# A change to a kernel

A Trainium2 kernel in raw Bass. Each change is traced through the code before it is run; then its result is given, and at the end why.

## The kernel

This version passes the check below.

~~~python
import concourse.bass as bass
import numpy as np
from concourse import mybir
from contextlib import ExitStack
P = 128
BATCH = 2048
TILES = BATCH // P
D = 128
TABLES = 26
SLOTS = TABLES + 1
PAD = 32
NG = SLOTS - 1
HALF = SLOTS // 2
PAIRS = SLOTS * (SLOTS - 1) // 2
N1, N2 = 512, 256
C1 = N1 // P
PARTS = 2
GATHERED = 16
HOT = TABLES - GATHERED
FOUR = 4
BLOCKS = P // PAD
TILE_COLUMNS = BLOCKS * GATHERED // FOUR
BOTTOM_SLOT = GATHERED
ROWS = 128
RING = 5
TURNED = 2
SHARING = 2
KEPT = 17
STAGES = 5
ONEHOTS = 6
BOTTOMS = 6
PIECE_MAX = 4
BITE = 2
GROUPS_PER_BANK = 16
CHUNKS = [min(P, PAIRS - P * c) for c in range(-(-PAIRS // P))]
TAKEN = [8, 9, 9, 10, 9, 10, 9]
GROUPS = len(TAKEN)
STARTS = [sum(TAKEN[:n]) for n in range(GROUPS + 1)]
GROUP_OF = [n for n in range(GROUPS) for _ in range(TAKEN[n])]
WIDE = PAD * max(TAKEN)
UNITS = BLOCKS * TILES
LAST = UNITS - 2 * BLOCKS
THIRD = 2
FIRST = [HOT * n for n in range(GROUPS + 1)]
ORDER = [list(range(HOT)) if n < 2 else list(range(HOT))[::-1] for n in range(GROUPS)]
LOOKUPS = [(n, u) for n in range(GROUPS) for u in ORDER[n]]
LEAD = 5
HEAD_TURNS = {2: 0, 4: 1, 5: 2, 7: 3, 8: 4}
TURN_FROM, TURN_TO = 12, UNITS - BLOCKS
BY_DMA = list(range(TURN_FROM, TURN_TO))
DIRECT = [n for n in range(UNITS) if n not in BY_DMA]
NTH = {n: k for order in (DIRECT, BY_DMA) for k, n in enumerate(order)}
JOBS = [(2 * m, 2 * m + 1) for m in range(TILES // 2 - 1)] + [(TILES - 2,), (TILES - 1,)]
JOB_OF = {t: (g, tiles.index(t)) for g, tiles in enumerate(JOBS) for t in tiles}
def fold_rows(k):
    ends = [0] + [-(-(HALF + P * (c + 1)) // NG) for c in range(len(CHUNKS) - 1)] + [HALF + 1]
    return ends[k], ends[k + 1]
def pieces(chunks, most):
    return list(range(0, chunks, most)) + [chunks]
def kept(begin, end):
    out = []
    while begin < end:
        stop = min(end, (begin // KEPT + 1) * KEPT)
        out.append((begin, stop, slice(begin % KEPT, begin % KEPT + stop - begin)))
        begin = stop
    return out
def pick(rows):
    order = sorted(range(TABLES), key=lambda f: (rows[f], f))
    return order[:HOT], sorted(order[HOT:])
def features(hot, gathered):
    return [1 + f for f in gathered] + [0] + [1 + f for f in hot]
def pair_row(a, b):
    f, g = min(a, b), max(a, b)
    return f * SLOTS - f * (f + 1) // 2 + g - f - 1
def folded_pairs():
    out = []
    for e in range(HALF, HALF + PAIRS):
        r, c = e // NG, e % NG
        if c >= HALF - r:
            out.append((HALF - r, c + 1))
        else:
            out.append((HALF + r, HALF + 1 + r + c))
    return out
def build(nc, table, rows_in, hot_ids, hot_tables, bottom_t, w1, b1, w2, row_vecs, out):
    fp32, fp32r, i16, i32 = mybir.dt.float32, mybir.dt.float32r, mybir.dt.int16, mybir.dt.int32
    ALU = mybir.AluOpType
    ACT = mybir.ActivationFunctionType
    HC = [t.shape[1] // D for t in hot_tables]
    HC_MAX = max(HC)
    PIECE = [pieces(c, PIECE_MAX) for c in HC]
    BITES = [pieces(c, BITE) for c in HC]
    FIRST_PIECE = [sum(len(p) - 1 for p in PIECE[:u]) for u in range(HOT + 1)]
    PIECE_OF = [(u, h) for u in range(HOT) for h in range(len(PIECE[u]) - 1)]
    ASKED = [(i, u, h) for i, (n, u) in enumerate(LOOKUPS) for h in range(len(BITES[u]) - 1)]
    FIRST_ASKED = [sum(1 for i, u, h in ASKED if LOOKUPS[i][0] < n) for n in range(GROUPS)]
    ASKED_AT = {(i, h): p for p, (i, u, h) in enumerate(ASKED)}
    PRODUCTS = [[PARTS * sum(HC[u] for u in order[:k]) for k in range(len(order) + 1)] for order in ORDER]
    with ExitStack() as ctx:
        def sb(name, shape, dt=fp32):
            return ctx.enter_context(nc.sbuf_tensor(name, shape, dt))
        def ps(name, shape, dt=fp32):
            return ctx.enter_context(nc.psum_tensor(name, shape, dt))
        def sem(name):
            return ctx.enter_context(nc.semaphore(name))
        ident = sb("ident", [P, P])
        rows_sb = sb("rows_sb", [P, (TILES + 1) * TILE_COLUMNS], i32)
        idx = rows_sb[:, TILE_COLUMNS:(TILES + 1) * TILE_COLUMNS]
        X = sb("X", [P, RING, BLOCKS, D])
        planes = sb("planes", [P, TURNED, BLOCKS, 2, D], i16)
        turned = sb("turned", [P, TURNED, 2 * BLOCKS, P], i16)
        XT = sb("XT", [P, KEPT, PAD, SLOTS])
        ids_wide = sb("ids_wide", [ROWS, HOT, WIDE], i16)
        row_number = sb("row_number", [P, HC_MAX], i16)
        row_value = sb("row_value", [P, HC_MAX])
        minus_number = sb("minus_number", [P, HC_MAX], i16)
        minus_value = sb("minus_value", [P, HC_MAX])
        stage_sb = sb("stage_sb", [ROWS, STAGES * PIECE_MAX * D])
        stage = [stage_sb[:, PIECE_MAX * D * s:PIECE_MAX * D * (s + 1)] for s in range(STAGES)]
        tab = [sb(f"tab{u}", [ROWS, PARTS, HC[u] * D], fp32r) for u in range(HOT)]
        onehot = [sb(f"onehot{s}", [ROWS, BITE, WIDE], fp32r) for s in range(ONEHOTS)]
        bottomT = sb("bottomT", [P, BOTTOMS, P])
        Z = sb("Z", [P, NG, PAD])
        folded = sb("folded", [P, HALF + 1, NG])
        fill_mask = sb("fill_mask", [P, HALF - 1, HALF - 1])
        w1_sb = sb("w1_sb", [P, len(CHUNKS) + 1, N1])
        w2_sb = sb("w2_sb", [P, C1, N2])
        b1_sb = sb("b1_sb", [P, C1])
        vec_sb = sb("vec_sb", [P, 2, N2])
        h1T = stage_sb[:, 0:C1 * 2 * P].rearrange("p (c s) -> p c s", c=C1)
        zt_at = [C1 * 2 * P + len(CHUNKS) * 2 * P * s for s in range(3)]
        ZT = [stage_sb[:, zt_at[s]:zt_at[s + 1]].rearrange("p (c t s) -> p c t s", t=2, s=P) for s in range(2)]
        h2 = sb("h2", [P, N2])
        y = sb("y", [P, TILES])
        distance = turned[:].rearrange("p s k r -> p (s k r)").bitcast(fp32)[:, 0:WIDE]
        xt_ps = ps("xt_ps", [P, 512])
        gram_ps = ps("gram_ps", [P, 2, 512])
        hot_ps = [ps(f"hot_ps{b}", [P, 512]) for b in range(2)]
        zt_ps = ps("zt_ps", [P, 512])
        h2_ps = ps("h2_ps", [P, 512])
        h1_ps = ps("h1_ps", [P, 512])
        rows_head_in = sem("rows_head_in")
        rows_loaded = sem("rows_loaded")
        idx_head_ready = sem("idx_head_ready")
        idx_ready = sem("idx_ready")
        gathered = [sem(f"gathered{g}") for g in range(RING)]
        ids_first_in = sem("ids_first_in")
        ids_low_in = sem("ids_low_in")
        ids_high_in = sem("ids_high_in")
        stage_in = [sem(f"stage_in{s}") for s in range(STAGES)]
        bottom_in = [sem(f"bottom_in{s}") for s in range(BOTTOMS // 2)]
        w1_in = sem("w1_in")
        w2_in = sem("w2_in")
        b1_in = sem("b1_in")
        vecs_in = sem("vecs_in")
        ident_zero = sem("ident_zero")
        ident_ready = sem("ident_ready")
        mask_ones = sem("mask_ones")
        mask_ready = sem("mask_ready")
        rows_counted = sem("rows_counted")
        row_values = sem("row_values")
        minus_counted = sem("minus_counted")
        minus_values = sem("minus_values")
        distance_ready = sem("distance_ready")
        onehot_shared = sem("onehot_shared")
        pads_zero = sem("pads_zero")
        zt_pads_zero = sem("zt_pads_zero")
        part0 = sem("part0")
        part1 = sem("part1")
        onehot_ready = sem("onehot_ready")
        piece_used = sem("piece_used")
        hot_full = sem("hot_full")
        hot_placed = sem("hot_placed")
        bottom_placed = sem("bottom_placed")
        planes_ready = sem("planes_ready")
        xt_full = sem("xt_full")
        turned_in = [sem(f"turned_in{s}") for s in range(TURNED)]
        xt_moved = sem("xt_moved")
        gram_full = sem("gram_full")
        z_ready = sem("z_ready")
        last_copied = sem("last_copied")
        last_folded = sem("last_folded")
        last_turned = sem("last_turned")
        last_moved = sem("last_moved")
        folded_high = sem("folded_high")
        folded_all = sem("folded_all")
        zt_full = sem("zt_full")
        zt_moved = sem("zt_moved")
        h1_full = sem("h1_full")
        h1_moved = sem("h1_moved")
        h2_full = sem("h2_full")
        h2_moved = sem("h2_moved")
        prod_done = sem("prod_done")
        y_out = sem("y_out")
        block = ctx.enter_context(nc.Block())
        def wait(eng, s, value):
            if value > 0:
                eng.wait_ge(s, value)
        def hot_bank(i):
            if i < FIRST[THIRD]:
                return hot_ps[i % 2]
            return (hot_ps[0], hot_ps[1], xt_ps)[(i - FIRST[THIRD]) % 3]
        def width(n):
            return PAD * TAKEN[n]
        def last_bank(c):
            return (zt_ps, gram_ps[:, 0, :], gram_ps[:, 1, :])[c]
        def h1_bank(g, c):
            if g < len(JOBS) - 1:
                return h1_ps[:, 2 * P * (c % 2):2 * P * (c % 2) + P * len(JOBS[g])]
            return (h1_ps, hot_ps[0], hot_ps[1], xt_ps)[c][:, 0:P]
        def slice_of(b):
            n = GROUP_OF[b] + 1
            if n == GROUPS:
                return n, 0, 0
            at = b - STARTS[n - 1]
            return n, PRODUCTS[n][-1] * at // TAKEN[n - 1], PRODUCTS[n][-1] * (at + 1) // TAKEN[n - 1]
        def ended(b):
            n, low, high = slice_of(b)
            return [FIRST[n] + k for k in range(HOT) if low < PRODUCTS[n % GROUPS][k + 1] <= high]
        def placed_in(b):
            early = STARTS[GROUP_OF[b] + 2] - KEPT if GROUP_OF[b] + 2 <= GROUPS else 0
            if b < early:
                return []
            if b == early:
                return [i for k in range(STARTS[GROUP_OF[b]], b + 1) for i in ended(k)]
            return ended(b)
        def pieces_ended(b):
            n, low, high = slice_of(b)
            return [ASKED_AT[FIRST[n] + k, h] for k, u in enumerate(ORDER[n % GROUPS]) for h in range(len(BITES[u]) - 1)
                    if low < PRODUCTS[n % GROUPS][k] + PARTS * BITES[u][h + 1] <= high]
        def is_shared(p):
            i, u, h = ASKED[p]
            return LOOKUPS[i][0] < SHARING and h == 1 and i > 0
        def shared_until(p):
            return sum(1 for k in range(p) if is_shared(k))
        def is_last(p):
            i, u, h = ASKED[p]
            return h == len(BITES[u]) - 2
        def asked_of(q):
            u, k = PIECE_OF[q]
            return [ASKED_AT[u, h] for h in range(len(BITES[u]) - 1) if PIECE[u][k] <= BITES[u][h] < PIECE[u][k + 1]]
        def wait_bottom(eng, t):
            eng.wait_ge(bottom_in[t // 2 % 3], 16 * (t // BOTTOMS + 1))
        @block.sync
        def _(sp):
            LOW = HOT // 2
            def turn(n):
                k = NTH[n]
                if k == 0:
                    sp.wait_ge(onehot_shared, shared_until(len(ASKED)))
                sp.wait_ge(planes_ready, k + 1)
                if k >= TURNED:
                    sp.wait_ge(xt_moved, BY_DMA[k - TURNED] + 1)
                sp.dma_start_transpose(turned[:, k % TURNED, :, :], planes[:, k % TURNED, :, :, :].rearrange("p k h d -> p (k h d)")
                                       ).then_inc(turned_in[k % TURNED], 16)
            def load_low_ids(n):
                sp.wait_ge(onehot_ready, ASKED_AT[FIRST[n - 1] + LOW, 0])
                if n <= SHARING:
                    sp.wait_ge(onehot_shared, shared_until(ASKED_AT[FIRST[n - 1] + LOW, 0]))
                sp.dma_start(ids_wide[:, 0:LOW, 0:width(n)],
                             hot_ids[n:n + 1, 0:LOW, 0:width(n)].to_broadcast([ROWS, LOW, width(n)])
                             ).then_inc(ids_low_in, 16)
            def load_high_ids(n):
                wait(sp, onehot_ready, ASKED_AT[FIRST[n], 0])
                if 0 < n <= SHARING:
                    sp.wait_ge(onehot_shared, shared_until(ASKED_AT[FIRST[n], 0]))
                sp.dma_start(ids_wide[:, LOW:HOT, 0:width(n)],
                             hot_ids[n:n + 1, LOW:HOT, 0:width(n)].to_broadcast([ROWS, HOT - LOW, width(n)])
                             ).then_inc(ids_high_in, 16)
            def load_piece(q):
                u, h = PIECE_OF[q]
                begin, end = PIECE[u][h], PIECE[u][h + 1]
                wait(sp, part1, q - STAGES + 1)
                sp.dma_start(stage[q % STAGES][:, 0:D * (end - begin)], hot_tables[u][:, D * begin:D * end]
                             ).then_inc(stage_in[q % STAGES], 16)
            def load_bottom(k):
                slot = k % (BOTTOMS // 2)
                if k >= BOTTOMS // 2:
                    sp.wait_ge(h1_full, C1 * (k - BOTTOMS // 2 + 1))
                    sp.wait_ge(bottom_placed, 2 * (k - BOTTOMS // 2 + 1))
                sp.dma_start(bottomT[:, 2 * slot:2 * slot + 2, :], bottom_t[:, 2 * k:2 * k + 2, :]
                             ).then_inc(bottom_in[slot], 16)
            sp.dma_start(rows_sb[:, 0:2 * TILE_COLUMNS], rows_in[:, 0:2 * TILE_COLUMNS]).then_inc(rows_head_in, 16)
            for q in range(STAGES):
                load_piece(q)
            sp.dma_start(rows_sb[:, 2 * TILE_COLUMNS:], rows_in[:, 2 * TILE_COLUMNS:]).then_inc(rows_loaded, 16)
            load_high_ids(0)
            for q in range(STAGES, FIRST_PIECE[HOT]):
                load_piece(q)
            sp.dma_start(b1_sb[:], b1).then_inc(b1_in, 16)
            load_bottom(0)
            load_low_ids(1)
            load_high_ids(1)
            load_bottom(1)
            load_bottom(2)
            sp.dma_start(w1_sb[:], w1).then_inc(w1_in, 16)
            sp.dma_start(w2_sb[:], w2).then_inc(w2_in, 16)
            sp.dma_start(vec_sb[:], row_vecs.to_broadcast([P, 2, N2])).then_inc(vecs_in, 16)
            for b in range(min(STARTS[1], TURN_FROM - LEAD), LAST):
                n = GROUP_OF[b]
                if b == STARTS[n] and n + 1 < GROUPS:
                    load_low_ids(n + 1)
                if b + LEAD in BY_DMA:
                    turn(b + LEAD)
                if b == STARTS[n] + 2 and n + 1 < GROUPS:
                    load_high_ids(n + 1)
                k = b // (2 * BLOCKS) + 1
                if b % (2 * BLOCKS) == 3 and BOTTOMS // 2 <= k < TILES // 2:
                    load_bottom(k)
            sp.wait_ge(prod_done, TILES)
            sp.dma_start(out, y[:]).then_inc(y_out, 16)
            sp.wait_ge(y_out, 16)
        @block.gpsimd
        def _(pool):
            pool.memset(ident[:], 0.0).then_inc(ident_zero, 1)
            pool.wait_ge(ident_zero, 1)
            pool.affine_select(out=ident[:], in_=ident[:], compare_op=ALU.not_equal, fill=1.0, base=0,
                               pattern=[[-1, P]], channel_multiplier=1).then_inc(ident_ready, 1)
            pool.iota(row_number[:], pattern=[[ROWS, HC_MAX]], base=0, channel_multiplier=1
                      ).then_inc(rows_counted, 1)
            pool.iota(minus_number[:], pattern=[[-ROWS, HC_MAX]], base=0, channel_multiplier=-1
                      ).then_inc(minus_counted, 1)
            pool.memset(fill_mask[:], 1.0).then_inc(mask_ones, 1)
            pool.wait_ge(mask_ones, 1)
            pool.affine_select(out=fill_mask[:], in_=fill_mask[:], compare_op=ALU.is_ge, fill=0.0,
                               base=HALF - 2, pattern=[[-1, HALF - 1], [-1, HALF - 1]], channel_multiplier=0
                               ).then_inc(mask_ready, 1)
            pool.wait_ge(idx_head_ready, 1)
            for n in range(UNITS):
                if n == BLOCKS:
                    pool.wait_ge(idx_ready, 1)
                before = n - RING
                if before >= 0 and before in BY_DMA:
                    pool.wait_ge(planes_ready, NTH[before] + 1)
                elif before >= 0:
                    pool.wait_ge(xt_full, NTH[before] + 1)
                for k in range(FOUR):
                    column = FOUR * n + k
                    pool.indirect_dma_start(X[:, n % RING, k, :], None, table,
                                            bass.IndirectOffsetOnAxis(idx[:, column:column + 1], 0)
                                            ).then_inc(gathered[n % RING], 16)
        @block.tensor
        def _(pe):
            def transposes(n):
                if n not in DIRECT:
                    return
                pe.wait_ge(gathered[n % RING], 16 * FOUR * (n // RING + 1))
                if NTH[n] > 0:
                    pe.wait_ge(xt_moved, DIRECT[NTH[n] - 1] + 1)
                for k in range(FOUR):
                    mm = pe.transpose(xt_ps[:, P * k:P * (k + 1)], X[:, n % RING, k, :], ident[:])
                mm.then_inc(xt_full, 1)
            def gram(b, count=1):
                t, j = b // BLOCKS, b % BLOCKS
                n = GROUP_OF[b + count - 1]
                if b == 0:
                    pe.wait_ge(pads_zero, 1)
                pe.wait_ge(xt_moved, b + count)
                if STARTS[n] in range(b, b + count):
                    pe.wait_ge(hot_placed, FIRST[n + 1])
                if j == 0:
                    pe.wait_ge(bottom_placed, t + 1)
                    wait(pe, z_ready, t)
                for pos in range(PAD * j, PAD * (j + count)):
                    group, q = pos // 4, pos % 4
                    at = NG * (group % GROUPS_PER_BANK)
                    sample = XT[:, (BLOCKS * t + pos // PAD) % KEPT, pos % PAD, :]
                    mm = pe.matmul(gram_ps[PAD * q:PAD * q + SLOTS, group // GROUPS_PER_BANK, at:at + NG],
                                   sample, sample[:, 1:SLOTS], start=True, stop=True)
                mm.then_inc(gram_full, count)
            def lookups(n, begin, end):
                for at in range(begin, end):
                    k = sum(1 for p in PRODUCTS[n][1:] if p <= at)
                    i, u = FIRST[n] + k, ORDER[n][k]
                    c, part = (at - PRODUCTS[n][k]) // PARTS, (at - PRODUCTS[n][k]) % PARTS
                    if at == PRODUCTS[n][k]:
                        wait(pe, hot_placed, i - (1 if i < FIRST[THIRD] + 2 else 2))
                    h = sum(1 for begin in BITES[u][1:] if begin <= c)
                    p = ASKED_AT[i, h]
                    if part == 0 and c == BITES[u][h]:
                        if n == 0 and c in PIECE[u]:
                            pe.wait_ge(part0, FIRST_PIECE[u] + PIECE[u].index(c) + 1)
                            pe.wait_ge(part1, FIRST_PIECE[u] + PIECE[u].index(c) + 1)
                        pe.wait_ge(onehot_ready, p + 1)
                        if is_shared(p):
                            pe.wait_ge(onehot_shared, shared_until(p + 1))
                    mm = pe.matmul(hot_bank(i)[:, 0:width(n)], tab[u][:, part, D * c:D * (c + 1)],
                                   onehot[p % ONEHOTS][:, c - BITES[u][h], 0:width(n)],
                                   start=(c == 0 and part == 0), stop=(c == HC[u] - 1 and part == PARTS - 1))
                    if at + 1 == PRODUCTS[n][k + 1]:
                        mm.then_inc(hot_full, 1)
                    elif part == PARTS - 1 and c + 1 == BITES[u][h + 1]:
                        mm.then_inc(piece_used, 1)
            def z_transposes(t):
                if t == 0:
                    pe.wait_ge(zt_pads_zero, 1)
                pe.wait_ge(folded_all, t + 1)
                wait(pe, zt_moved, t)
                pairs = folded[:].rearrange("p r c -> p (r c)")[:, HALF:HALF + PAIRS]
                for c, k in enumerate(CHUNKS):
                    mm = pe.transpose(zt_ps[0:k, P * c:P * (c + 1)], pairs[:, P * c:P * c + k], ident[:])
                mm.then_inc(zt_full, 1)
            def layer1(g, c):
                tiles = JOBS[g]
                count = len(tiles)
                if c == 0:
                    if g == 0:
                        pe.wait_ge(w1_in, 16)
                    pe.wait_ge(zt_moved, tiles[-1] + 1)
                    wait_bottom(pe, tiles[0])
                if c % 2 == 0:
                    wait(pe, h1_moved, C1 * g + c)
                bottom = tiles[0] % BOTTOMS
                pe.matmul(h1_bank(g, c), w1_sb[:, len(CHUNKS), P * c:P * (c + 1)],
                          bottomT[:, bottom:bottom + count, :], start=True, stop=False)
                for j, k in enumerate(CHUNKS):
                    mm = pe.matmul(h1_bank(g, c), w1_sb[0:k, j, P * c:P * (c + 1)],
                                   ZT[g % 2][0:k, j, 0:count, :], start=False, stop=(j == len(CHUNKS) - 1))
                mm.then_inc(h1_full, 1)
            def bottoms_last(begin, end):
                g = len(JOBS) - 1
                wait_bottom(pe, TILES - 1)
                pe.wait_ge(h1_moved, C1 * g)
                pe.wait_ge(hot_placed, len(LOOKUPS))
                if end == C1:
                    pe.wait_ge(xt_moved, UNITS)
                for c in range(begin, end):
                    pe.matmul(h1_bank(g, c), w1_sb[:, len(CHUNKS), P * c:P * (c + 1)],
                              bottomT[:, (TILES - 1) % BOTTOMS, :], start=True, stop=False)
            def z_transpose_last(c):
                k = CHUNKS[c]
                pe.wait_ge(last_folded, c + 1)
                if c == 0:
                    pe.wait_ge(zt_moved, TILES - 1)
                pairs = folded[:].rearrange("p r c -> p (r c)")[:, HALF:HALF + PAIRS]
                pe.transpose(last_bank(c)[0:k, 0:P], pairs[:, P * c:P * c + k], ident[:]).then_inc(last_turned, 1)
            def layer1_last(c, j):
                g = len(JOBS) - 1
                k = CHUNKS[j]
                if c == 0:
                    pe.wait_ge(last_moved, j + 1)
                mm = pe.matmul(h1_bank(g, c), w1_sb[0:k, j, P * c:P * (c + 1)], ZT[g % 2][0:k, j, 0, :],
                               start=False, stop=(j == len(CHUNKS) - 1))
                if j == len(CHUNKS) - 1:
                    mm.then_inc(h1_full, 1)
            def layer2(t, begin=0, end=C1):
                g = JOB_OF[t][0]
                if t == 0:
                    pe.wait_ge(w2_in, 16)
                if begin == 0:
                    wait(pe, h2_moved, t)
                for c in range(begin, end):
                    pe.wait_ge(h1_moved, C1 * g + c + 1)
                    mm = pe.matmul(h2_ps[:, 0:N2], h1T[:, c, P * (t % 2):P * (t % 2 + 1)], w2_sb[:, c, :],
                                   start=(c == 0), stop=(c == C1 - 1))
                if end == C1:
                    mm.then_inc(h2_full, 1)
            def mlp(t, j):
                g = t // 2 - 1
                if j == 1 and t > 0:
                    z_transposes(t - 1)
                if g >= 0:
                    if t % 2 == 0 and j >= 2:
                        layer1(g, j - 2)
                    if t % 2 == 1 and j < 2:
                        layer1(g, j + 2)
                    if t % 2 == 1 and j >= 2:
                        layer2(2 * g + j - 2)
            def half_tile(b):
                t, j = b // BLOCKS, b % BLOCKS
                lookups(*slice_of(b))
                if b + LEAD < TURN_FROM:
                    transposes(b + LEAD)
                lookups(*slice_of(b + 1))
                gram(b, 2)
                mlp(t, j)
                mlp(t, j + 1)
                if b + 1 + LEAD < TURN_FROM:
                    transposes(b + 1 + LEAD)
            def last_blocks():
                b, t = LAST, TILES - 2
                pe.wait_ge(hot_placed, 1 + max(i for i in range(len(LOOKUPS)) if hot_bank(i) is xt_ps))
                gram(b, 2)
                z_transposes(t - 1)
                transposes(b + 4)
                layer1(len(JOBS) - 3, 0)
                layer1(len(JOBS) - 3, 1)
                gram(b + 2, 2)
                transposes(b + 5)
                layer1(len(JOBS) - 3, 2)
                layer1(len(JOBS) - 3, 3)
                layer2(t - 2)
                layer2(t - 1)
                b, t = LAST + BLOCKS, TILES - 1
                gram(b)
                z_transposes(t - 1)
                transposes(b + 2)
                layer1(len(JOBS) - 2, 0)
                layer1(len(JOBS) - 2, 1)
                gram(b + 1)
                layer1(len(JOBS) - 2, 2)
                layer1(len(JOBS) - 2, 3)
                transposes(b + 3)
                gram(b + 2)
                bottoms_last(0, C1 - 1)
                gram(b + 3)
                layer2(t - 1, 0, C1 - 1)
                z_transpose_last(0)
                layer2(t - 1, C1 - 1, C1)
                z_transpose_last(1)
                bottoms_last(C1 - 1, C1)
                for c in range(C1):
                    layer1_last(c, 0)
                z_transpose_last(2)
                for c in range(C1):
                    for j in range(1, len(CHUNKS)):
                        layer1_last(c, j)
                layer2(t)
            pe.wait_ge(ident_ready, 1)
            for u in range(HOT):
                lookups(0, PRODUCTS[0][u], PRODUCTS[0][u + 1])
                if u in HEAD_TURNS:
                    transposes(HEAD_TURNS[u])
            for b in range(0, LAST, 2):
                half_tile(b)
            last_blocks()
        def move_direct(eng, copy, b):
            eng.wait_ge(xt_full, NTH[b] + 1)
            wait(eng, gram_full, b - KEPT + 1)
            copy(XT[:, b % KEPT, :, 0:GATHERED].rearrange("d s (k f) -> d s k f", f=FOUR),
                 xt_ps[:].rearrange("d (k s f) -> d s k f", s=PAD, f=FOUR)).then_inc(xt_moved, 1)
        def move_turned(eng, copy, b):
            slot = NTH[b] % TURNED
            words = XT[:].bitcast(i16).rearrange("d b s (f h) -> d b s f h", h=2)
            eng.wait_ge(turned_in[slot], 16 * (NTH[b] // TURNED + 1))
            wait(eng, gram_full, b - KEPT + 1)
            for h in range(2):
                moved = copy(words[:, b % KEPT, :, 0:GATHERED, h].rearrange("d s (k f) -> d s k f", f=FOUR),
                             turned[:, slot, h::2, :].rearrange("d k (s f) -> d s k f", f=FOUR))
            moved.then_inc(xt_moved, 1)
        @block.vector
        def _(dve):
            def one_hot(p):
                if p >= len(ASKED):
                    return
                i, u, h = ASKED[p]
                n = LOOKUPS[i][0]
                if p == 0:
                    dve.wait_ge(ids_first_in, 16)
                k = i - FIRST[n]
                if h == 0 and k == (1 if n == 0 else 0):
                    dve.wait_ge(ids_low_in, 16 * (n + 1))
                if k == HOT // 2 and h == 0:
                    dve.wait_ge(ids_high_in, 16 * (n + 1))
                before = p - ONEHOTS
                if before >= 0 and is_last(before):
                    dve.wait_ge(hot_full, ASKED[before][0] + 1)
                elif before >= 0:
                    dve.wait_ge(piece_used, sum(1 for k in range(before + 1) if not is_last(k)))
                for c in range(BITES[u][h], BITES[u][h + 1] - (1 if is_shared(p) else 0)):
                    compared = dve.tensor_scalar(onehot[p % ONEHOTS][:, c - BITES[u][h], 0:width(n)],
                                                 ids_wide[:, k, 0:width(n)], row_value[:, c:c + 1], None, ALU.is_equal)
                compared.then_inc(onehot_ready, 1)
            def z_transpose(t):
                dve.wait_ge(gram_full, BLOCKS * (t + 1))
                wait(dve, folded_all, t)
                dve.transpose(Z[:].rearrange("p g (b m) -> p g b m", b=2),
                              gram_ps[:, :, 0:NG * GROUPS_PER_BANK].rearrange("p b (m g) -> p g b m", g=NG)
                              ).then_inc(z_ready, 1)
            def fold(t):
                dve.wait_ge(z_ready, t + 1)
                wait(dve, zt_full, t)
                dve.tensor_copy(folded[:], Z[:, :, HALF::-1].rearrange("p g f -> p f g")).then_inc(folded_high, 1)
                dve.wait_ge(folded_high, t + 1)
                first = PAD * (HALF - 1) + HALF + 1 + PAD + 1
                low = Z[:].rearrange("p g f -> p (g f)")[:, first:first + (PAD + 1) * (HALF - 1)]
                dve.copy_predicated(folded[:, 1:HALF, 0:HALF - 1], fill_mask[:].bitcast(i32),
                                    low.rearrange("p (r c) -> p r c", c=PAD + 1)[:, :, 0:HALF - 1]
                                    ).then_inc(folded_all, 1)
            def fold_last(k):
                begin, end = fold_rows(k)
                if k == 0:
                    dve.wait_ge(z_ready, TILES)
                    dve.wait_ge(zt_full, TILES - 1)
                dve.tensor_copy(folded[:, begin:end, :],
                                Z[:, :, HALF::-1].rearrange("p g f -> p f g")[:, begin:end, :]).then_inc(last_copied, 1)
                dve.wait_ge(last_copied, k + 1)
                first = PAD * (HALF - 1) + HALF + 1 + PAD + 1
                low = Z[:].rearrange("p g f -> p (g f)")[:, first:first + (PAD + 1) * (HALF - 1)]
                low = low.rearrange("p (r c) -> p r c", c=PAD + 1)
                r, e = max(begin, 1), min(end, HALF)
                dve.copy_predicated(folded[:, r:e, 0:HALF - 1], fill_mask[:, r - 1:e - 1, :].bitcast(i32),
                                    low[:, r - 1:e - 1, 0:HALF - 1]).then_inc(last_folded, 1)
            def move_zt(t):
                g, at = JOB_OF[t]
                dve.wait_ge(zt_full, t + 1)
                if t == 0:
                    dve.wait_ge(part1, FIRST_PIECE[HOT])
                wait(dve, h1_full, C1 * (g - 1))
                dve.tensor_copy(ZT[g % 2][:, :, at, :],
                                zt_ps[:, 0:len(CHUNKS) * P].rearrange("p (c s) -> p c s", s=P)).then_inc(zt_moved, 1)
            def layer3(t):
                if t == 0:
                    dve.wait_ge(vecs_in, 16)
                dve.wait_ge(h2_full, t + 1)
                wait(dve, prod_done, t)
                dve.tensor_tensor(h2[:], h2_ps[:, 0:N2], vec_sb[:, 0, :], ALU.add).then_inc(h2_moved, 1)
                dve.wait_ge(h2_moved, t + 1)
                dve.scalar_tensor_tensor(h2[:], h2[:], 0.0, vec_sb[:, 1, :], ALU.max, ALU.mult,
                                         accum_out=y[:, t:t + 1]).then_inc(prod_done, 1)
            def split_second(q):
                u, h = PIECE_OF[q]
                at = slice(D * PIECE[u][h], D * PIECE[u][h + 1])
                dve.wait_ge(part0, q + 1)
                dve.tensor_tensor(tab[u][:, 1, at], stage[q % STAGES][:, 0:at.stop - at.start], tab[u][:, 0, at],
                                  ALU.subtract).then_inc(part1, 1)
            def step(b):
                t, j = b // BLOCKS, b % BLOCKS
                if j == 0 and t > 0:
                    z_transpose(t - 1)
                if j == 2 and 0 < t < TILES - 2:
                    move_zt(t - 1)
                freed = pieces_ended(b)
                for p in freed[:1]:
                    one_hot(p + ONEHOTS)
                if 3 <= t < TILES - 2 and t % 2 == 1 and j == 3:
                    layer3(t - 3)
                for p in freed[1:]:
                    one_hot(p + ONEHOTS)
                if j == 0 and t > 0:
                    fold(t - 1)
                if t >= 4 and t % 2 == 0 and j == 0:
                    if t == TILES - 2:
                        move_zt(t - 1)
                    layer3(t - 3)
                if t == TILES - 2 and j == 2:
                    layer3(t - 2)
                if t == TILES - 1 and j == 0:
                    move_zt(t - 1)
                    layer3(t - 2)
            chunks = idx.rearrange("p (t c) -> p t c", t=TILES)
            starts = rows_sb[:, 0:TILE_COLUMNS].rearrange("p (t c) -> p t c", t=1)
            dve.wait_ge(rows_head_in, 16)
            dve.tensor_tensor(chunks[:, 0:1, :], chunks[:, 0:1, :], starts, ALU.add).then_inc(idx_head_ready, 1)
            dve.wait_ge(rows_counted, 1)
            dve.tensor_copy(row_value[:], row_number[:]).then_inc(row_values, 1)
            dve.wait_ge(minus_counted, 1)
            dve.tensor_copy(minus_value[:], minus_number[:]).then_inc(minus_values, 1)
            dve.wait_ge(row_values, 1)
            for q in range(FIRST_PIECE[HOT]):
                if q == FIRST_PIECE[1]:
                    dve.wait_ge(rows_loaded, 16)
                    dve.tensor_tensor(chunks[:, 1:, :], chunks[:, 1:, :],
                                      starts.to_broadcast([P, TILES - 1, TILE_COLUMNS]), ALU.add).then_inc(idx_ready, 1)
                for p in asked_of(q):
                    one_hot(p)
                split_second(q)
            dve.memset(gram_ps[:], 0.0).then_inc(pads_zero, 1)
            dve.wait_ge(mask_ready, 1)
            for p in range(FIRST_ASKED[1], FIRST_ASKED[1] + ONEHOTS):
                one_hot(p)
            for b in range(TILES * BLOCKS):
                step(b)
            z_transpose(TILES - 1)
            for k in range(len(CHUNKS)):
                fold_last(k)
            layer3(TILES - 2)
            layer3(TILES - 1)
        @block.scalar
        def _(act):
            def move(n):
                if n in DIRECT:
                    move_direct(act, nc.scalar.copy, n)
                else:
                    move_turned(act, nc.scalar.copy, n)
            def split_words(n):
                if n not in BY_DMA:
                    return
                k = NTH[n]
                act.wait_ge(gathered[n % RING], 16 * FOUR * (n // RING + 1))
                if k >= TURNED:
                    act.wait_ge(turned_in[k % TURNED], 16 * (k // TURNED))
                act.copy(planes[:, k % TURNED, :, :, :],
                         X[:, n % RING, :, :].bitcast(i16).rearrange("p k (d h) -> p k h d", h=2)
                         ).then_inc(planes_ready, 1)
            def place_hot(i):
                n, u = LOOKUPS[i]
                act.wait_ge(hot_full, i + 1)
                wait(act, gram_full, STARTS[n + 1] - KEPT)
                for begin, end, at in kept(STARTS[n], STARTS[n + 1]):
                    columns = slice(PAD * (begin - STARTS[n]), PAD * (end - STARTS[n]))
                    placed = act.copy(XT[:, at, :, BOTTOM_SLOT + 1 + u],
                                      hot_bank(i)[:, columns].rearrange("d (b s) -> d b s", s=PAD))
                placed.then_inc(hot_placed, 1)
            def place_bottom(t):
                if t == TILES:
                    return
                wait(act, gram_full, BLOCKS * (t + 1) - KEPT)
                wait_bottom(act, t)
                bottoms = bottomT[:, t % BOTTOMS, :].rearrange("d (q g) -> d g q", q=4)
                for begin, end, at in kept(BLOCKS * t, BLOCKS * (t + 1)):
                    rows = slice(PAD // 4 * (begin - BLOCKS * t), PAD // 4 * (end - BLOCKS * t))
                    placed = act.copy(XT[:, at, :, BOTTOM_SLOT].rearrange("d b (g q) -> d (b g) q", q=4), bottoms[:, rows, :])
                placed.then_inc(bottom_placed, 1)
            def relu(g, c):
                tiles = JOBS[g]
                act.wait_ge(h1_full, C1 * g + (c + 1 if g == len(JOBS) - 1 else c - c % 2 + 2))
                if c == 0:
                    wait(act, h2_full, tiles[0] if len(tiles) == 2 else tiles[0] - 1)
                if g == 0 and c == 0:
                    act.wait_ge(part1, FIRST_PIECE[HOT])
                at = P * (tiles[0] % 2)
                act.activation(h1T[:, c, at:at + P * len(tiles)], h1_bank(g, c), ACT.Relu,
                               bias=b1_sb[:, c:c + 1]).then_inc(h1_moved, 1)
            def split_first(q):
                u, h = PIECE_OF[q]
                at = slice(D * PIECE[u][h], D * PIECE[u][h + 1])
                act.wait_ge(stage_in[q % STAGES], 16 * (q // STAGES + 1))
                act.copy(tab[u][:, 0, at], stage[q % STAGES][:, 0:at.stop - at.start]).then_inc(part0, 1)
            def relus(t, j):
                g = t // 2 - 1
                if t < TILES - 2 and g >= 0 and t % 2 == 1 and j % 2 == 0:
                    relu(g, j)
                    relu(g, j + 1)
            def step(b):
                t, j = b // BLOCKS, b % BLOCKS
                relus(t, j)
                placed = placed_in(b)
                for i in placed[:1]:
                    place_hot(i)
                split_words(b + LEAD)
                for p in pieces_ended(b):
                    one_hot_share(p + ONEHOTS)
                for i in placed[1:]:
                    place_hot(i)
                if j == 2:
                    place_bottom(t + 1)
                if b + LEAD < TURN_FROM:
                    move(b + LEAD)
                if b + LEAD - 1 in BY_DMA:
                    move(b + LEAD - 1)
            def last_blocks():
                b = LAST
                place_bottom(TILES - 1)
                move(b + 4)
                relu(len(JOBS) - 3, 0)
                relu(len(JOBS) - 3, 1)
                move(b + 5)
                relu(len(JOBS) - 3, 2)
                relu(len(JOBS) - 3, 3)
                move(b + 6)
                for c in range(C1):
                    relu(len(JOBS) - 2, c)
                move(b + 7)
                for k in range(len(CHUNKS)):
                    act.wait_ge(last_turned, k + 1)
                    act.copy(ZT[(len(JOBS) - 1) % 2][0:CHUNKS[k], k, 0, :], last_bank(k)[0:CHUNKS[k], 0:P]
                             ).then_inc(last_moved, 1)
                for c in range(C1):
                    relu(len(JOBS) - 1, c)
            LOW = HOT // 2
            act.dma_start(ids_wide[:, 0:1, 0:width(0)], hot_ids[0:1, 0:1, 0:width(0)].to_broadcast([ROWS, 1, width(0)])
                          ).then_inc(ids_first_in, 16)
            act.dma_start(ids_wide[:, 1:LOW, 0:width(0)],
                          hot_ids[0:1, 1:LOW, 0:width(0)].to_broadcast([ROWS, LOW - 1, width(0)])
                          ).then_inc(ids_low_in, 16)
            act.memzero(zt_ps[:]).then_inc(zt_pads_zero, 1)
            def one_hot_share(p):
                if p >= len(ASKED) or not is_shared(p):
                    return
                i, u, h = ASKED[p]
                n, c = LOOKUPS[i][0], BITES[u][h + 1] - 1
                if n == 0 and u == 1:
                    act.wait_ge(minus_values, 1)
                if u == (1 if n == 0 else 0):
                    act.wait_ge(ids_low_in, 16 * (n + 1))
                if u == HOT // 2:
                    act.wait_ge(ids_high_in, 16 * (n + 1))
                before = p - ONEHOTS
                if before >= 0 and is_last(before):
                    act.wait_ge(hot_full, ASKED[before][0] + 1)
                elif before >= 0:
                    act.wait_ge(piece_used, sum(1 for k in range(before + 1) if not is_last(k)))
                wait(act, onehot_shared, shared_until(p))
                act.activation(distance[:, 0:width(n)], ids_wide[:, u, 0:width(n)], ACT.Abs, bias=minus_value[:, c:c + 1]
                               ).then_inc(distance_ready, 1)
                act.wait_ge(distance_ready, shared_until(p) + 1)
                act.activation(onehot[p % ONEHOTS][:, c - BITES[u][h], 0:width(n)], distance[:, 0:width(n)], ACT.Relu,
                               bias=1.0, scale=-1.0).then_inc(onehot_shared, 1)
            for u in range(HOT):
                for q in range(FIRST_PIECE[u], FIRST_PIECE[u + 1]):
                    split_first(q)
                    for p in asked_of(q):
                        one_hot_share(p)
                if u > 0:
                    place_hot(u - 1)
                if u - 1 in HEAD_TURNS:
                    move(HEAD_TURNS[u - 1])
            for p in range(FIRST_ASKED[1], FIRST_ASKED[1] + ONEHOTS - 1):
                one_hot_share(p)
            place_hot(HOT - 1)
            if HOT - 1 in HEAD_TURNS:
                move(HEAD_TURNS[HOT - 1])
            one_hot_share(FIRST_ASKED[1] + ONEHOTS - 1)
            act.wait_ge(b1_in, 16)
            place_bottom(0)
            for b in range(LAST):
                step(b)
            last_blocks()
def kernel(**inputs):
    import numpy as _np
    import concourse.bacc as _bacc
    from concourse import mybir as _mybir
    from concourse.bass_utils import run_bass_kernel_spmd as _run
    tables = [_np.asarray(inputs[f"tbl_{f}"]) for f in range(TABLES)]
    hot, rest = pick([t.shape[0] for t in tables])
    ids = _np.asarray(inputs["ids"])
    pos = _np.arange(P)
    lane = PAD * (pos % 4) + pos // 4
    sample = lane[None, :] * TILES + _np.arange(TILES)[:, None]
    starts = _np.cumsum([0] + [tables[f].shape[0] for f in rest])[:-1].astype(_np.int32)
    wanted = ids[sample][:, :, rest].reshape(TILES, BLOCKS, PAD, GATHERED // FOUR, FOUR)
    columns = wanted.transpose(2, 4, 0, 1, 3).reshape(P, TILES * TILE_COLUMNS)
    starts = _np.tile(starts.reshape(GATHERED // FOUR, FOUR).T, (PAD, BLOCKS))
    hot_ids = _np.zeros((GROUPS, HOT, WIDE), _np.int16)
    blocks = ids[sample][:, :, hot].reshape(TILES * BLOCKS, PAD, HOT)
    for n in range(GROUPS):
        hot_ids[n, :, :PAD * TAKEN[n]] = blocks[STARTS[n]:STARTS[n + 1]].reshape(-1, HOT).T[ORDER[n]]
    feature = features(hot, rest)
    pairs = [pair_row(feature[a], feature[b]) for a, b in folded_pairs()]
    order = pairs + [0] * (P * len(CHUNKS) - PAIRS) + [PAIRS + d for d in range(D)]
    w1 = _np.asarray(inputs["W_top1"])[order].reshape(len(CHUNKS) + 1, P, N1).transpose(1, 0, 2)
    host = {
        "table": _np.concatenate([tables[f] for f in rest], axis=0),
        "rows": _np.concatenate([starts, columns], axis=1),
        "hot_ids": hot_ids,
        "bottom_t": _np.asarray(inputs["r_bottom_output"]).reshape(P, TILES, D).transpose(2, 1, 0),
        "w1": w1,
        "b1": _np.asarray(inputs["b_top1"]).reshape(C1, P).T,
        "w2": _np.asarray(inputs["W_top2"]).reshape(C1, P, N2).transpose(1, 0, 2),
        "vecs": _np.stack([_np.asarray(inputs["b_top2"]), _np.asarray(inputs["W_top3"])[:, 0]])[None],
    }
    for u, f in enumerate(hot):
        padded = _np.pad(tables[f], ((0, -tables[f].shape[0] % ROWS), (0, 0)))
        host[f"hot{u}"] = padded.reshape(-1, ROWS, D).transpose(1, 0, 2).reshape(ROWS, -1)
    nc = _bacc.Bacc("TRN2", target_bir_lowering=False, num_devices=1, dynamic_dma_scratch_size=2048)
    arrays, dram = {}, {}
    for name, a in host.items():
        a = _np.ascontiguousarray(a)
        arrays[f"in_{name}_dram"] = a
        dram[name] = nc.dram_tensor(f"in_{name}_dram", a.shape, _mybir.dt.from_np(a.dtype), kind="ExternalInput").ap()
    out = nc.dram_tensor("out_0_dram", (P, TILES), _mybir.dt.float32, kind="ExternalOutput").ap()
    build(nc, dram["table"], dram["rows"], dram["hot_ids"], [dram[f"hot{u}"] for u in range(HOT)],
          dram["bottom_t"], dram["w1"], dram["b1"], dram["w2"], dram["vecs"], out)
    r = _run(nc, [arrays], core_ids=[0])
    return _np.asarray(r.results[0]["out_0_dram"]).reshape(BATCH, 1)
~~~

## The check

Each version is built for the chip and then run in the instruction-level simulator with its race detector on. The run must end, and the outputs must be finite and agree with the reference within bounds. A version can fail by a data race, a semaphore race, a deadlock, NaN or inf, wrong values, a read of memory that it has not written, or a refusal by the build. The simulator fills memory that was never written with NaN and refuses most reads of bytes that still belong to an earlier tile.

## Change 1, to the kernel above

~~~diff
--- before.py
+++ after.py
@@ -22,7 +22,7 @@
 TILE_COLUMNS = BLOCKS * GATHERED // FOUR
 BOTTOM_SLOT = GATHERED
 ROWS = 128
-RING = 5
+RING = 6
 TURNED = 2
 SHARING = 2
 KEPT = 17
@@ -33,19 +33,19 @@
 BITE = 2
 GROUPS_PER_BANK = 16
 CHUNKS = [min(P, PAIRS - P * c) for c in range(-(-PAIRS // P))]
-TAKEN = [8, 9, 9, 10, 9, 10, 9]
+TAKEN = [4, 8, 9, 9, 9, 9, 8, 8]
 GROUPS = len(TAKEN)
 STARTS = [sum(TAKEN[:n]) for n in range(GROUPS + 1)]
 GROUP_OF = [n for n in range(GROUPS) for _ in range(TAKEN[n])]
 WIDE = PAD * max(TAKEN)
 UNITS = BLOCKS * TILES
 LAST = UNITS - 2 * BLOCKS
-THIRD = 2
+THIRD = 3
 FIRST = [HOT * n for n in range(GROUPS + 1)]
 ORDER = [list(range(HOT)) if n < 2 else list(range(HOT))[::-1] for n in range(GROUPS)]
 LOOKUPS = [(n, u) for n in range(GROUPS) for u in ORDER[n]]
 LEAD = 5
-HEAD_TURNS = {2: 0, 4: 1, 5: 2, 7: 3, 8: 4}
+HEAD_TURNS = {3: 0, 5: 1, 6: 2, 8: 3, 9: 4}
 TURN_FROM, TURN_TO = 12, UNITS - BLOCKS
 BY_DMA = list(range(TURN_FROM, TURN_TO))
 DIRECT = [n for n in range(UNITS) if n not in BY_DMA]
@@ -726,12 +726,16 @@
                 relus(t, j)
                 placed = placed_in(b)
                 for i in placed[:1]:
-                    place_hot(i)
+                    if i not in ended(b):
+                        place_hot(i)
                 split_words(b + LEAD)
+                for i in placed[1:]:
+                    if i not in ended(b):
+                        place_hot(i)
                 for p in pieces_ended(b):
+                    if is_last(p) and ASKED[p][0] in placed:
+                        place_hot(ASKED[p][0])
                     one_hot_share(p + ONEHOTS)
-                for i in placed[1:]:
-                    place_hot(i)
                 if j == 2:
                     place_bottom(t + 1)
                 if b + LEAD < TURN_FROM:
~~~

### Trace

**1. Hunks.**
- `RING` 5→6: alters `X`, the list `gathered`, slot `n % RING`, and the release unit `n - RING`.
- `TAKEN` goes from seven to eight groups: alters `STARTS`, `WIDE`, `FIRST`, `LOOKUPS`, matmul widths, `hot_ids`, SP loads and XT placement.
- `THIRD` 2→3: the lookup from which `xt_ps` serves as a third bank.
- `HEAD_TURNS`: direct transposes 0..4 move to after lookups 3, 5, 6, 8, 9.
- ACT `step`: `place_hot` of lookups ended in this block now sits among the `one_hot_share` calls, and `split_words` can precede it.

**2. Shapes and space.** 4+8+9+9+9+9+8+8 = 64 = UNITS. STARTS = 0,4,12,21,30,39,48,56,64. WIDE = 288. `X` grows by 2048 B per partition; `ids_wide` loses 10·32·2 = 640 B and `onehot` 6·2·32·4 = 1536 B. The net is -128 B. One semaphore is added. A 288-column fp32 output is 1152 B, inside one 2 KiB bank. The host builds `hot_ids` from GROUPS and WIDE, so its eighth row exists.

**3. Ring of six.** The gather of unit 6 waits `xt_full` ≥ 1, unit 17 waits `xt_full` ≥ 12 (unit 11), unit 18 waits `planes_ready` ≥ 1 (unit 12), and unit 60 waits for unit 54's planes. Readers wait `16 * FOUR * (n // RING + 1)`: unit 5 needs 64 on slot 5, unit 60 needs 704 on slot 0. A slot's next four DMAs start only after its reader has passed that wait, so no later increment can fill the count. Units 4 and 5 still wait `idx_ready`.

**4. Does the new head close a cycle?** PE does lookup 9, then `transposes(4)`, which waits `xt_moved` ≥ 4. ACT does `place_hot(8)`, `move(3)` at u=9, and `transposes(3)` came after lookup 8. The five shares that follow wait on pieces no later than the next-to-last of group 0, which PE reaches without `move(4)`. ACT then does `place_hot(9)` and, by the existing `if HOT - 1 in HEAD_TURNS`, `move(4)`. `transposes(5)` waits for exactly that. Every move has its issuer.

**5. Group 1 in four blocks.** Blocks 0 and 1 hold half of ten lookups on two banks. PE starts lookup i after `hot_placed` ≥ i-1. Under the former order, shares could wait for later pieces while an earlier result stayed unplaced. Now the last piece of i triggers `place_hot(i)` before `one_hot_share(p + ONEHOTS)`. A share waits for piece p, already needed by that point, so PE can continue to i+2. Is each lookup placed once? Its last piece ends at `PRODUCTS[k+1]`, inside the same `(low, high]` as `ended(b)`; entries outside `ended(b)` go through the first two loops. Coverage is exact and ascending. `move(5)` follows block 0's pieces, just as `transposes(5)` follows slice 0 on PE.

**6. `placed_in`.** The early blocks are: group 0, -5; group 1, 4; group 2, 13; group 3, 22; group 4, 31; group 5, 39; group 6, 47 (before its start at 48). At block 12 nothing is placed; block 13 takes `ended(12)` and `ended(13)`. The last group's slice is (8,0,0), which yields no lookup or piece and no bad index.

**7. Can the XT wait block PE?** Placement at block 13 needs `gram_full` ≥ 13, from `gram(12, 2)`, which follows slices 12 and 13. PE would stick if it began the fourth lookup there, since i=33 waits `hot_placed` ≥ 31. Those slices are 2/9 of the products, and `ORDER` from group 2 on puts the largest table first, so three lookups exceed 3/10. The fourth does not begin. Slices 30 and 31 give the same bound. Block 22 needs `gram(20, 2)`, which waits for `hot_placed` ≥ 40; block 20 supplies it. Block 39 needs `gram(38, 2)`, waiting for 60, supplied by block 38. Group 2, still on two banks, needs only `gram_full` ≥ 4, finished by `gram(2, 2)`.

**8. Third bank.** Direct transposes end with unit 11, in block 6. Group 3 lookups start in block 12, after `gram(10, 2)` waited `xt_moved` ≥ 12, so ACT's last read of `xt_ps` is complete. Handover: i=30 waits 29, freeing bank 0 from i=28; i=31 waits 30, freeing bank 1 from i=29. i=33 waits 31, freeing bank 0 again. At the tail the last `xt_ps` user is i=77, and PE waits 78 before `transposes(60)`. With THIRD left at 2, group 2 in blocks 4..6 would have met the transposes; that case is absent.

**9. ID loads.** SP's loop begins at min(4, 7) = 4, so `load_low_ids(2)` is issued at once and `load_high_ids(2)` at 6, with no turn ahead. Both wait for group 1's comparisons and shares. Later loads come at 12, 21, 30, 39, 48, with high halves two blocks later, all below LAST. `distance` aliases `turned`; `turn(12)` waits for all `onehot_shared`, whose last share is requested in block 3.

**10. Could DVE wait for IDs that SP issues behind a turn?** At 12, SP first needs `split_words(16)` of ACT block 11. DVE holding at group 3's first one-hot has already made all of group 2, so PE and ACT reach it. Boundary 39 is tighter: `turn(43)` needs ACT block 38, whose `relu(3, 2)` needs half-tile 36 past `z_transposes(8)`, hence `fold(8)` in DVE block 36. That sticks only if block 36 already asks for group 6, meaning slices 37 and 38 hold at most five pieces. The last five pieces are at most 20 products, so 90 products in all suffice to avoid it. The table sizes are not printed, so this is not closed absolutely.

**11. Tail.** Slice 55 ends group 7, block 55 places i=79, and `gram(56, 2)` waits for 80. `move(59)` occurs in block 55. The tail hot-bank reuse still waits `hot_placed` ≥ 80.

**12. Weighing.** No unordered access, wrong index or illegal operand emerged. The riskiest new access is `xt_ps` as group 3's bank, closed by `pe.wait_ge(xt_moved, b + count)` in `gram(10, 2)`. The residual risk is a slot-order deadlock at boundary 39, dependent on unseen table sizes. The forecast is a pass.

Verdict before the run: it passes the check (chance of passing: 81 in 100).

### Result

The version passed the check. It also gave the right result on a Trainium2 chip.

## Why change 1 passed

A near version failed with a data race:

~~~text
PsumBankConflict: PSUM bank conflict (core 0): PE WRITE(xt_ps) and the earlier Activation READ(xt_ps) both use PSUM bank 0, partitions 0-31, and nothing orders them: the earlier instruction is Activation instruction #100 and engine PE is only synchronized with Activation instructions through #97.
Prior Instruction I-7330 : ACT TensorCopy wait:S[xt_full]>=10 out=[dt.float32@XT_set+7776:[[14688, 128], [27, 32], [1, 16]]] in=[dt.float32@xt_ps_set:[[512, 128], [4, 32], [128, 4], [1, 4]]]  update:S[xt_moved]++1
[cut]
~~~

From that version to this one:

~~~diff
--- before.py
+++ after.py
@@ -41,5 +41,5 @@
 UNITS = BLOCKS * TILES
 LAST = UNITS - 2 * BLOCKS
-THIRD = 2
+THIRD = 3
 FIRST = [HOT * n for n in range(GROUPS + 1)]
 ORDER = [list(range(HOT)) if n < 2 else list(range(HOT))[::-1] for n in range(GROUPS)]
~~~

The easiest place to break was `xt_ps`, which holds both the direct transposes and, through `hot_bank`, every third lookup from `FIRST[THIRD]`.

With `THIRD = 2`, lookup 22 would be the first in `xt_ps`. Group 2 now runs from block 4, because `STARTS[1]` is 4, while transposes run up to unit 11 in block 6. PE would issue `transposes(9)` and then write the bank after only `hot_placed` ≥ 20, which is met before `move(9)`. The near message fits: the ACT read waits `xt_full>=10`, which is `move(9)`, and PE is synchronized only through #97. The PE instruction is cut, so lookup 22 in slice 5 is likely.

With `THIRD = 3` the first such lookup is 32, in group 3, whose lookups start in block 12. By then `gram(10, 2)` has waited `xt_moved` ≥ 12, and lookup 32 waits `hot_placed` ≥ 30, whose last placement follows `move(11)` on ACT. The old kernel was safe with `THIRD = 2` because `STARTS[1]` was 8: `place_hot(19)`, in ACT block 7, followed `move(11)`.

The rule, one bank and two engines only when ordered, is in the message and in the Trainium skill's PSUM page.

The trace in hindsight. Step 8 decided it: it moved the first `xt_ps` lookup past the last head transpose and foresaw the clash with `THIRD` at 2.

Step 5 is false in "Blocks 0 and 1 hold half of ten lookups": slices divide products, and tables ascend there, so half the products can hold more than five lookups.

Step 10 is false in "90 products in all suffice": slice 36 ends at 70 of 90, and five full pieces are 20 products, so the piece ending at 70 counts as ended. More than 90 are needed for that bound.

Step 10 rested on table sizes that are not printed. The simulator run settles that boundary 39 does not deadlock there; the chip run separately gave the right result.

To carry over. When a regrouping moves work earlier and a PSUM bank passes from one use to another at a fixed group, recompute the first block of the new use and find the wait that covers the other engine's last read of the old use.
